# A change to a kernel

A Trainium2 kernel in raw Bass. Each change is traced through the code before it is run; then its result is given, and at the end why.

## The inputs

The reference program's inputs, by name, type and shape:

~~~text
L0_attn_x: float32 [8, 256, 128]
L0_attn_Wq: float32 [128, 128]
L0_attn_bq: float32 [128]
L0_attn_Wk: float32 [128, 128]
L0_attn_bk: float32 [128]
L0_attn_Wv: float32 [128, 128]
L0_attn_bv: float32 [128]
L0_attn_Wo: float32 [128, 128]
L0_attn_bo: float32 [128]
L0_ffn_wg: float32 [64, 128]
L0_ffn_shared_w1: float32 [768, 128]
L0_ffn_shared_w2: float32 [128, 384]
L0_ffn_expert_w1: float32 [64, 768, 128]
L0_ffn_expert_w2: float32 [64, 128, 384]
L1_attn_Wq: float32 [4, 128, 128]
L1_attn_bq: float32 [4, 128]
L1_attn_Wk: float32 [4, 128, 128]
L1_attn_bk: float32 [4, 128]
L1_attn_Wv: float32 [4, 128, 128]
L1_attn_bv: float32 [4, 128]
L1_attn_Wo: float32 [4, 128, 128]
L1_attn_bo: float32 [4, 128]
L1_attn_W1: float32 [4, 128, 512]
L1_attn_b1: float32 [4, 512]
L1_attn_W2: float32 [4, 512, 128]
L1_attn_b2: float32 [4, 128]
L1_attn_ln1_s: float32 [4, 128]
L1_attn_ln1_b: float32 [4, 128]
L1_attn_ln2_s: float32 [4, 128]
L1_attn_ln2_b: float32 [4, 128]
L1_attn_lnf_s: float32 [128]
L1_attn_lnf_b: float32 [128]
L1_ffn_w_router: float32 [128]
L1_ffn_w_block: float32 [128, 128]
~~~

## The kernel

This version passes the check below. Parts that the changes do not touch are left out, as marked.

~~~python
from contextlib import ExitStack
import numpy as np
import concourse.bass as bass
from concourse import mybir
ALU = mybir.AluOpType
ACT = mybir.ActivationFunctionType
AX = mybir.AxisListType
F32 = mybir.dt.float32
F16 = mybir.dt.float16
I32 = mybir.dt.int32
U32 = mybir.dt.uint32
P = 128
D = 128
BATCH, SEQ = 8, 256
TOK = BATCH * SEQ
TILES = TOK // P
GT = 4
GROUP = GT * P
GROUPS = TOK // GROUP
HEADS, DH = 16, 8
# ... lines 21 to 26 left out
LAYERS, FF = 4, 512
FFB = FF // P
# ... lines 29 to 42 left out
C_BEFORE = C_PE + 2 * D
# ... lines 44 to 73 left out
        self.eng, self.sem, self.n, self.off = eng, sem, 0, 0
# ... lines 75 to 87 left out
def program(nc, cst, xt0, xr0, l0w, l0p, l0r, bo0, l0s, ew, l1w, l1p, l1r, fin_r, mod_w, out):
    with ExitStack() as ctx:
# ... lines 90 to 92 left out
        def sem(name):
            if name not in sems:
                sems[name] = ctx.enter_context(nc.semaphore(name))
            return sems[name]
# ... lines 97 to 99 left out
        C = sb("consts", [C_ALL])
# ... lines 101 to 125 left out
        A = carve([("xt", (TOK,), F32), ("w", (4 * P,), F32), ("z", (2, GT, 2 * D), F32), ("kp", (2, GT, D), F32),
# ... lines 127 to 139 left out
        NORMS = {"first": (0, 0), "combine": (0, GROUPS), "final": (0, 2 * GROUPS),
                 "norm1": (1, 0), "second": (1, GROUPS * LAYERS), "norm2": (2, 0), "last": (2, GROUPS * LAYERS)}
# ... lines 142 to 147 left out
        rstd = sb("rstd", [6, GT])
# ... lines 149 to 173 left out
        B = carve([("h", (GROUPS, GT, D), F32), ("ht", (GROUPS, GROUP), F32), ("q", (GROUPS, GROUP), F32),
                   ("z", (GROUPS, GT * Z), F32), ("kp", (GROUPS, GT, D), F32), ("eq", (2, GROUP), F32),
# ... lines 176 to 178 left out
        late = [B["kp"][:, m] for m in range(GROUPS)] + [B["eq"][:, m] for m in range(2)]
        late = [(a if len(a.shape) == 2 else a.rearrange("p i d -> p (i d)")) for a in late]
        layer_cols = sb("layer_cols", [LAYERS, LP])
        bq_up = sb("bq_up", [LAYERS])
# ... lines 183 to 199 left out
        def tiles(buf, g):
            return buf[:, GT * g:GT * (g + 1)]
# ... lines 202 to 205 left out
        def norm_stats(v, ch, kind, n, g, src, shifted=False):
            s = 2 * NORMS[kind][0] + g % 2
            for i in range(GT):
                k = ch.did(v.bn_stats(stats[:, s, i, :], src[:, i, :]))
            ch.after(k)
            v.sem_inc(sem("steps"))
            for i in range(GT):
                k = ch.did(v.bn_aggr(mv[:, s, i, :], stats[:, s, i, :]))
            ch.after(k)
            if shifted or kind in ("first", "second", "last"):
                v.tensor_scalar(neg_mean[:, s, :], mv[:, s, :, 0], -1.0, None, ALU.mult)
            v.tensor_scalar(veps[:, s, :], mv[:, s, :, 1], EPS_LN, None, ALU.add).then_inc(
                sem(f"var{NORMS[kind][0]}_ready"), 1)
        def norm_rstd(pool, kind, n, g):
            which, before = NORMS[kind]
            s = 2 * which + g % 2
            pool.wait_ge(sem(f"var{which}_ready"), before + n + 1)
            pool.tensor_tensor(rstd[:, s, :], veps[:, s, :], minus_half[:], ALU.pow).then_inc(
                sem(f"rstd{which}_ready"), 1)
        def norm_shift(pool, kind, n, g):
            which, before = NORMS[kind]
            s = 2 * which + g % 2
# ... lines 228 to 245 stand in the diff
        LAG = 2
        FIRST, REST = range(0, 3), range(3, RB)
        def tiles_at(buf, g):
            return buf[:, bass.ds(g * GT, GT), :]
        flat_ring = ring[:].rearrange("p j n -> p (j n)")
        w_qkv, w_o = flat_ring[:, 0:3 * P], flat_ring[:, 3 * P:4 * P]
        w_up, w_down = flat_ring[:, 4 * P:8 * P], flat_ring[:, 8 * P:12 * P]
        at = LW
        lrows = flat_ring[:, at:at + 4 * LAYERS * D].rearrange("p (l n) -> p l n", l=LAYERS)
        at += 4 * LAYERS * D
        mod_sb, fin_rows = flat_ring[:, at:at + 2 * D], flat_ring[:, at + 2 * D:at + 4 * D]
        at += 4 * D
        scores = flat_ring[:, at:at + 2 * GROUP].rearrange("p (s n) -> p s n", s=2)
        at += 2 * GROUP
        at_spare = at
        spare = [hidden[:].rearrange("p a n -> p (a n)")[:, TOPK * D * k:TOPK * D * (k + 1)] for k in range(4)]
        spare += [flat_ring[:, at + TOPK * D * k:at + TOPK * D * (k + 1)] for k in range(4)]
        spare += [arena[:, at_relu + TOPK * D * k:at_relu + TOPK * D * (k + 1)] for k in range(6)]
        spare += [gates[:].rearrange("p i e -> p (i e)"), logits[:].rearrange("p i e -> p (i e)")]
        def returned_in(i):
            experts = 16 * NE // RING
            if i < 2:
# ... lines 268 to 279 left out
        x2, state, plus = x1, shared, x1t[:].rearrange("p (i d) -> p i d", d=D)
        ITEMS = GROUPS * LAYERS
        def pipeline(eng, fill, slot, tail, body=None):
            fill()
            with eng.Fori(1, LAYERS) as l:
# ... lines 285 to 290 left out
            slot(ITEMS - 1, ITEMS - 1, 1)
            tail()
        def item(k, back):
            return 0 <= k - back < ITEMS
# ... lines 295 to 322 left out
        def key_value_parts(g, odd, t):
            out = A["kvp"][:, g % 2, t, :].rearrange("p (e o h d) -> p o e h d", o=2, h=HEADS, d=DH)[:, odd]
            kp = A["kp"][:, g % 2, t, :].rearrange("p (h d) -> p h d", d=DH)
            val = A["z"][:, g % 2, t, D:2 * D].rearrange("p (e o h) -> p o e h", o=2, h=HEADS)[:, odd]
            return (out, kp.unsqueeze(1).to_broadcast([P, DH // 2, HEADS, DH]),
# ... lines 328 to 334 left out
        def _(sp):
# ... lines 336 to 353 left out
            for g in range(GROUPS):
                sp.wait_ge(sem("x1_ready"), g + 1)
                sp.dma_start(rows[:, GT * g:GT * g + GT, 0:D], tiles(x1, g)).then_inc(sem("rows_out"), 16)
                if g:
                    sp.wait_ge(sem("gates_ready"), g)
                    sp.dma_start(rows[:, GT * (g - 1):GT * g, D:ROUTED], tiles(gates, g - 1)).then_inc(sem("rows_out"), 16)
            sp.wait_ge(sem("gates_ready"), GROUPS)
            sp.dma_start(rows[:, GT * (GROUPS - 1):, D:ROUTED], tiles(gates, GROUPS - 1)).then_inc(sem("rows_out"), 16)
# ... lines 362 to 364 left out
            sp.wait_ge(sem("rows_mm"), NE + LAG - 1)
            sp.dma_start(w_qkv, l1w[0][:, 0:3 * P]).then_inc(sem("second_xt_then_qkv_in"), 16)
            sp.dma_start(layer_cols[:], l1p).then_inc(sem("cols_in"), 16)
            sp.dma_start(lrows, l1r.rearrange("l a d -> l (a d)").partition_broadcast(P)).then_inc(sem("rows_in"), 16)
            sp.dma_start(w_o, l1w[0][:, 3 * P:4 * P]).then_inc(sem("wo_then_o_in"), 16)
            mine = returned_dram.rearrange("(i p k) d -> i p (k d)", p=P, k=TOPK)
            for u in range(BACK):
                sp.wait_ge(sem(f"scattered{u}"), 16 * RB * len(range(u, NEG, BACK)))
            for i in range(TILES):
                sp.dma_start(spare[i], mine[i]).then_inc(returned_in(i)[0], 16)
            sp.dma_start(w_up, l1w[0][:, 4 * P:8 * P]).then_inc(sem("xt_then_up_in"), 16)
            sp.dma_start(w_down, l1w[0][:, 8 * P:12 * P]).then_inc(sem("sw_then_down_in"), 16)
            sp.dma_start(mod_sb, mod_w).then_inc(sem("l0p_then_mod_in"), 16)
            sp.dma_start(fin_rows, fin_r.rearrange("a d -> (a d)").partition_broadcast(P)).then_inc(sem("xr_then_fin_in"), 16)
            with sp.Fori(1, LAYERS) as l:
                w = l1w[bass.ds(l, 1)].rearrange("a p n -> (a p) n")
                sp.wait_ge(sem("kv1_mm"), 2 * GROUPS * l)
                sp.dma_start(w_qkv, w[:, 0:3 * P]).then_inc(sem("second_xt_then_qkv_in"), 16)
                sp.wait_ge(sem("out1_mm"), GROUPS * l)
                sp.dma_start(w_o, w[:, 3 * P:4 * P]).then_inc(sem("wo_then_o_in"), 16)
                sp.wait_ge(sem("up_mm"), FFB * GROUPS * l)
                sp.dma_start(w_up, w[:, 4 * P:8 * P]).then_inc(sem("xt_then_up_in"), 16)
# ... lines 387 to 393 stand in the diff
        def _(pe):
            cum, ones = C[:, C_CUM:C_CUM + P], C[:, C_ONES:C_ONES + P]
            tile_of = lambda t: slice(P * t, P * t + P)
            def project_first(g):
                if g == 1:
                    pe.wait_ge(sem("second_xt_then_qkv_in"), 16)
                if g == 2:
                    pe.wait_ge(sem("xt_then_up_in"), 16)
                if g:
                    pe.wait_ge(sem("q_parts"), g)
                if g >= 2:
                    pe.wait_ge(sem("rden_ready"), g - 1)
                if g >= 3:
                    pe.wait_ge(sem("logits_ready"), g - 2)
                pe.matmul(bank[0][:], w0[:, W_Q:W_Q + P], cols(xt, g), start=True, stop=True).then_inc(sem("q_mm_then_score_mm"), 1)
                for h in range(2):
                    if g:
                        pe.wait_ge(sem("z0_ready"), 2 * (g - 1) + h + 1)
                    if g >= 2 and h == 0:
                        pe.wait_ge(sem("inv_den_ready"), g - 1)
                    if g >= 3 and h == 1:
                        pe.wait_ge(sem("x1t_ready"), g - 2)
# ... lines 416 to 420 left out
            def sum_keys(g):
# ... lines 422 to 425 left out
                for t in range(GT):
                    if t % 2:
                        pe.matmul(to[:, tile_of(t)], A["kp"][:, g % 2, t - 1, :], ones, start=True, stop=False)
                    mm = pe.matmul(to[:, tile_of(t)], A["kp"][:, g % 2, t, :], cum, start=(t % 2 == 0), stop=True)
# ... lines 430 to 442 left out
            def first_state(g):
# ... lines 444 to 447 left out
                for b in range(2):
                    mm = pe.matmul(bank[1][:, P * b:P * b + P], A["kp"][:, g % 2, 2 * b, :],
# ... lines 450 to 536 left out
            def shared_hidden(g, f):
# ... lines 538 to 549 left out
                up, plain = hidden_banks(m)
                pe.matmul(bank[up][:], sw1[:, P * (FB + f):P * (FB + f) + P], cols(x1t, g), start=True, stop=True)
# ... lines 552 to 671 left out
            for n in range(NE):
                Q, j = n // EG, n % EG
                if n >= LAG:
                    done = expert_result(n - LAG)
                if j == 0 and Q >= 2:
                    done = turn_results(Q - 2, 1)
                elif j in (1, 2) and Q < NEG - 1:
                    done = turn_inputs(Q + 1, j - 1)
                elif j == 3 and Q >= 1:
                    done = turn_results(Q - 1, 0)
                if n:
                    done.then_inc(sem("rows_mm"), 1)
# ... lines 684 to 722 left out
            def turn(src, b, done):
                for t in range(GT):
                    mm = pe.transpose(bank[b][:, P * t:P * t + P], src[:, t, :], ident)
                mm.then_inc(sem(done), 1)
# ... lines 727 to 751 left out
            def sum_kv(n, k, g):
# ... lines 753 to 755 left out
                elif k >= 2:
                    pe.wait_ge(sem("x_ready"), n + 2 if k < ITEMS - 1 else ITEMS + 1)
                for t in range(GT):
                    mm = pe.matmul(bank[5][:, (D + 1) * (t // 2):(D + 1) * (t // 2 + 1)], B["kp"][:, g, t, :],
# ... lines 760 to 762 left out
                pe.wait_ge(sem("kvm_ready"), n + 1)
                if k >= 2:
                    pe.wait_ge(sem("relu_ready"), FFB * (n - 1))
                for t in range(GT):
                    mm = pe.matmul(bank[6 + t // 2][:, (D + HEADS) * (t % 2):(D + HEADS) * (t % 2 + 1)],
                                   B["q"][:, g, P * t:P * t + P], kvm(g)[:, t // 2, :], start=True, stop=True)
                mm.then_inc(sem("num_mm"), 1)
            def turn_attention(n, k, g):
                pe.wait_ge(sem("an1_ready"), n + 1)
                if k >= 1:
                    pe.wait_ge(sem("at_ready"), n)
                turn(B["h"][:, g], 1, "turned2")
            def output(n, k, g, l):
                pe.wait_ge(sem("wo_then_o_in"), 16 * (l + 2))
                pe.wait_ge(sem("at_ready"), n + 1)
                if k < 2:
                    pe.wait_ge(sem("q1_ready"), n + 1)
                elif k < ITEMS - 1:
                    pe.wait_ge(sem("q1_ready"), n + 2)
                else:
                    pe.wait_ge(sem("mid_ready"), n)
                for t in range(GT):
                    mm = pe.matmul(bank[2][:, P * t:P * t + P], B["ht"][:, g, P * t:P * t + P], w_o,
                                   start=True, stop=True)
                mm.then_inc(sem("out1_mm"), 1)
            def turn_norm2(n, k, g):
                pe.wait_ge(sem("h2_ready"), n + 1)
                if k == 0:
                    pe.wait_ge(sem("ht_ready"), n + 2)
                elif k < ITEMS - 2:
                    pe.wait_ge(sem("ht_ready"), n + 3)
                else:
                    pe.wait_ge(sem("h2t_ready"), n)
                turn(B["h"][:, g], 0, "turned3")
            def up(n, k, g, l):
                pe.wait_ge(sem("xt_then_up_in"), 16 * (l + 2))
                pe.wait_ge(sem("h2t_ready"), n + 1)
                for f in range(FFB):
                    if k >= ITEMS - 2 and (f < 2 or k == ITEMS - 1):
                        pe.wait_ge(sem("relu_ready"), FFB * (n - 1) + f + 1)
                    elif f == 0:
                        pe.wait_ge(sem("z_ready"), 2 * (n + (3 if k else 2)))
                    elif f == 2:
                        pe.wait_ge(sem("an1_ready"), n + 2)
                    pe.matmul(bank[(3, 4, 6, 7)[f]][:], w_up[:, P * f:P * f + P], B["ht"][:, g], start=True,
                              stop=True).then_inc(sem("up_mm"), 1)
            def down(n, k, g, l):
                pe.wait_ge(sem("sw_then_down_in"), 16 * (l + 2))
                pe.wait_ge(sem("relu_ready"), FFB * (n + 1))
                if k < ITEMS - 2:
                    pe.wait_ge(sem("kvm_ready"), n + 3)
                else:
                    pe.wait_ge(sem("x_ready"), GROUPS + n)
                for t in range(GT):
                    for f in range(FFB):
                        mm = pe.matmul(bank[5][:, P * t:P * t + P],
                                       B["relu"][:, g % 2, f, P * t:P * t + P], w_down[:, P * f:P * f + P],
                                       start=(f == 0), stop=(f == FFB - 1))
                mm.then_inc(sem("down_mm"), 1)
            def turn_x3(g):
# ... lines 823 to 825 left out
                else:
                    pe.wait_ge(sem("at_ready"), ITEMS)
                turn(state[:, GT * g:GT * g + GT], 1, "turned_x3")
            def score(g):
                if g == 0:
                    pe.wait_ge(sem("l0p_then_mod_in"), 48)
                    pe.wait_ge(sem("mid_ready"), ITEMS)
# ... lines 833 to 842 left out
            def transform(g):
                if g:
                    pe.wait_ge(sem("gelu_ready"), g)
                else:
                    pe.wait_ge(sem("h2t_ready"), ITEMS)
                for t in range(GT):
                    mm = pe.matmul(bank[0][:, P * t:P * t + P], B["ht"][:, g, P * t:P * t + P], mod_sb[:, P:2 * P],
                                   start=True, stop=True)
                mm.then_inc(sem("block_mm"), 1)
            def slot(t, k, l):
                g = k % GROUPS
                sum_kv(t - 1, k - 1, (g - 1) % GROUPS)
                turn_norm1(t, k, g)
                attend(t - 1, k - 1, (g - 1) % GROUPS)
                project(t, k, g, layer_of(l, k, 0))
                turn_attention(t - 1, k - 1, (g - 1) % GROUPS)
                turn_norm2(t - 2, k - 2, (g - 2) % GROUPS)
                down(t - 3, k - 3, (g - 3) % GROUPS, layer_of(l, k, 3))
                output(t - 1, k - 1, (g - 1) % GROUPS, layer_of(l, k, 1))
                up(t - 2, k - 2, (g - 2) % GROUPS, layer_of(l, k, 2))
            def tail():
                last, g = ITEMS - 1, GROUPS - 1
                sum_kv(last, last, g)
                attend(last, last, g)
                down(last - 2, last - 2, g - 2, LAYERS - 1)
                turn_attention(last, last, g)
# ... lines 869 to 881 stand in the diff
                    score(f)
                    transform(f)
                    own_scores(f)
                turn_x3(3)
                score(3)
                own_scores(3)
                transform(3)
            def sum_rows(i, b, t):
                landed, count = returned_in(i)
                pe.wait_ge(landed, count)
                for k in range(TOPK):
                    mm = pe.matmul(bank[b][:, tile_of(t)], ident, spare[i][:, D * k:D * k + D], start=(k == 0),
                                   stop=(k == TOPK - 1))
                mm.then_inc(sem("rows_summed"), 1)
            def fill():
                sum_rows(3, 0, 3)
                sum_rows(GT + 2, 6, 2)
                sum_rows(GT + 3, 6, 3)
                sum_rows(2 * GT, 1, 0)
                sum_rows(2 * GT + 1, 1, 1)
                turn_norm1(0, 0, 0)
                project(0, 0, 0, 0)
# ... lines 904 to 913 left out
                turn_norm2(0, 0, 0)
# ... lines 915 to 918 left out
                up(0, 0, 0, 0)
# ... lines 920 to 925 left out
        def _(act):
# ... lines 927 to 952 left out
            def keep_logits(g):
                act.wait_ge(sem("logits_mm"), g + 1)
                act.activation(tiles(logits, g), bank3(0, NE), ACT.Copy).then_inc(sem("logits_ready"), 1)
            def exp_gates(g):
# ... lines 957 to 961 left out
                act.activation(tiles(best_exp, g), tiles(best_exp, g), ACT.Exp).then_inc(sem("best_exp_ready"), 1)
# ... lines 963 to 985 left out
            for g in range(GROUPS):
# ... lines 987 to 989 left out
                if g:
                    norm_apply_scalar(act, "first", g - 1, g - 1, A["xs"], tiles(x1, g - 1), "x1_ready")
# ... lines 992 to 1012 left out
            norm_apply_scalar(act, "first", GROUPS - 1, GROUPS - 1, A["xs"], tiles(x1, GROUPS - 1), "x1_ready")
# ... lines 1014 to 1068 left out
            def norm2_columns(n, g, l):
                act.wait_ge(sem("turned3"), n + 1)
                act.sem_inc(sem("steps"))
                act.activation(B["ht"][:, g], bank[0][:], ACT.Identity, bias=layer_col(l, 4),
                               scale=layer_col(l, 3)).then_inc(sem("h2t_ready"), 1)
            def relus(n, g, l, which=range(FFB)):
                for f in which:
                    act.wait_ge(sem("up_mm"), FFB * n + f + 1)
                    act.sem_inc(sem("steps"))
                    act.activation(B["relu"][:, g % 2, f], bank[(3, 4, 6, 7)[f]][:], ACT.Relu,
                                   bias=layer_col(l, 5 + f)).then_inc(sem("relu_ready"), 1)
            def apply_second(g):
                norm_apply_scalar(act, "second", g, g, B["h"][:, g], tiles(state, g), "x3_ready")
            def keep_x3t(g):
                act.wait_ge(sem("turned_x3"), g + 1)
                act.activation(B["ht"][:, g], bank[1][:], ACT.Copy).then_inc(sem("x3t_ready"), 1)
# ... lines 1085 to 1091 left out
                act.activation(own_s[:, GT * g:GT * g + GT], bank3(1)[:, :, 0], ACT.Copy).then_inc(sem("own_ready"), 1)
            def gelu(g):
                act.wait_ge(sem("block_mm"), g + 1)
                act.activation(B["q"][:, g].rearrange("p (i d) -> p i d", d=D), bank3(0),
                               ACT.Gelu_apprx_tanh).then_inc(sem("gelu_ready"), 1)
            def twice(g):
                act.activation(B["kp"][:, g], tiles(state, g), ACT.Copy, scale=2.0).then_inc(sem("twice_ready"), 1)
            def slot(t, k, l):
                g = k % GROUPS
                if item(k, 0):
                    norm1_columns(t, g, layer_of(l, k, 0))
                    exp_q(t, k, g, layer_of(l, k, 0))
                if item(k, 1):
                    attention_columns(t - 1, (g - 1) % GROUPS)
                if item(k, 2):
                    norm2_columns(t - 2, (g - 2) % GROUPS, layer_of(l, k, 2))
                if item(k, 0):
                    exp_k(t, k, g)
                if item(k, 2):
                    relus(t - 2, (g - 2) % GROUPS, layer_of(l, k, 2))
            def tail():
                last, g = ITEMS - 1, GROUPS - 1
# ... lines 1114 to 1130 stand in the diff
                twice(1)
                keep_x3t(2)
                apply_second(3)
                keep_scores(2)
                gelu(2)
                keep_own(2)
                twice(2)
                keep_x3t(3)
                keep_scores(3)
# ... lines 1140 to 1147 stand in the diff
                norm_apply_scalar(act, "norm1", g, g, tiles(state, g), B["h"][:, g], "h1_ready")
            def fill():
                act.activation(B["ek"][:, 0, 0, 0:1], minus_one[:], ACT.Exp)
                norm1_columns(0, 0, 0)
                exp_q(0, 0, 0, 0)
                begin_x(1)
                exp_k(0, 0, 0)
                apply_norm1(1)
                attention_columns(0, 0)
                norm1_columns(1, 1, 0)
                begin_x(2)
                exp_q(1, 1, 1, 0)
                exp_k(1, 1, 1)
                norm2_columns(0, 0, 0)
                apply_norm1(2)
                relus(0, 0, 0, (0, 1))
                begin_x(3)
                relus(0, 0, 0, (2, 3))
                attention_columns(1, 1)
                norm1_columns(2, 2, 0)
                exp_q(2, 2, 2, 0)
                exp_k(2, 2, 2)
# ... lines 1170 to 1173 left out
        def _(pool):
# ... lines 1175 to 1185 left out
            def key_values(g, odd, which):
                for t in which:
                    pool.tensor_tensor(*key_value_parts(g, odd, t), ALU.mult).then_inc(sem("kvp_ready"), 1)
            def add_bias(g):
# ... lines 1190 to 1192 left out
                pool.tensor_tensor(tiles(xr, g), tiles(xr, g), bo_bc[:].unsqueeze(1).to_broadcast([P, GT, D]),
# ... lines 1194 to 1197 left out
            for g in range(GROUPS):
                if g:
                    norm_rstd(pool, "first", g - 1, g - 1)
# ... lines 1201 to 1208 left out
            norm_rstd(pool, "first", GROUPS - 1, GROUPS - 1)
# ... lines 1210 to 1251 left out
            def add_bo(n, g, l):
                pool.wait_ge(sem("h1_ready"), n + 1)
                pool.sem_inc(sem("steps"))
                pool.tensor_tensor(tiles(plus, g), tiles(state, g), row_of(l, 2), ALU.add).then_inc(sem("plus_bo"), 1)
            def add_b2(n, g, l):
                pool.wait_ge(sem("mid_ready"), n + 1)
                pool.sem_inc(sem("steps"))
                pool.tensor_tensor(tiles(plus, g), tiles(state, g), row_of(l, 3), ALU.add).then_inc(sem("plus_b2"), 1)
            def scale_shift_early(kind, g):
                norm_rstd(pool, kind, g, g)
                norm_shift(pool, kind, g, g)
            def fill():
                norm_rstd(pool, "combine", 0, 0)
                norm_rstd(pool, "norm1", 0, 0)
# ... lines 1266 to 1270 left out
                norm_rstd(pool, "norm2", 0, 0)
# ... lines 1272 to 1279 left out
            def slot(t, k, l):
                g = k % GROUPS
                add_bo(t, g, layer_of(l, k, 0))
                add_b2(t - 2, (g - 2) % GROUPS, layer_of(l, k, 2))
                norm_rstd(pool, "norm2", t - 2, g - 2)
                if item(k, -1):
                    norm_rstd(pool, "norm1", t + 1, g + 1)
                if k == ITEMS - 1:
                    norm_rstd(pool, "final", 0, 0)
                    add_last_bias(3)
            def add_last_bias(g):
                pool.wait_ge(sem("xr_then_fin_in"), 32)
                pool.wait_ge(sem("x_ready"), g + 1)
                pool.tensor_tensor(tiles(x2, g), tiles(x2, g), fin_rows[:, D:2 * D].unsqueeze(1).to_broadcast([P, GT, D]),
                                   ALU.add).then_inc(sem("plus_lnf"), 1)
            def scale_shift(kind, done, f):
                if f >= 2:
                    pool.wait_ge(sem(done), f - 1)
                norm_rstd(pool, kind, f, f)
                norm_shift(pool, kind, f, f)
            def add_x3(f):
                pool.wait_ge(sem("gelu_ready"), f + 1)
                pool.tensor_tensor(B["q"][:, f], B["q"][:, f], tiles(state, f).rearrange("p i d -> p (i d)"),
                                   ALU.add).then_inc(sem("processed_ready"), 1)
            def tail():
# ... lines 1305 to 1312 stand in the diff
                norm_rstd(pool, "final", 2, 2)
                scale_shift("second", "x3_ready", 2)
                add_x3(0)
                norm_rstd(pool, "final", 3, 3)
# ... lines 1317 to 1324 stand in the diff
            pool.wait_ge(sem("rows_in"), 16)
            pipeline(pool, fill, slot, tail)
        @block.vector
        def _(v):
            ch = Chain(v, sem("vector_step"))
            v.wait_ge(sem("l0p_then_mod_in"), 32)
            ch.after(ch.did(v.tensor_scalar(kv_bias[:, 0:D], kv_bias[:, 0:D], 1.0, None, ALU.add)))
            def add_kv_bias(g):
                if g >= 2:
                    v.wait_ge(sem("kvp_ready"), products_done(g - 2, 1))
                    v.wait_ge(sem("state0_mm"), g - 1)
                for h in range(2):
                    v.wait_ge(sem("kv_mm"), 2 * g + h + 1)
                    v.tensor_tensor(A["z"][:, g % 2, 2 * h:2 * h + 2, :],
                                    bank[1 + h][:].rearrange("p (i n) -> p i n", i=2),
                                    kv_bias[:].unsqueeze(1).to_broadcast([P, 2, 2 * D]), ALU.add).then_inc(
                        sem("z0_ready"), 1)
            def query(g):
                v.wait_ge(sem("q_parts"), g + 1)
                if g >= 2:
                    v.wait_ge(sem("sums_mm"), 5 * (g - 1))
                v.scalar_tensor_tensor(A["q"][:, g % 2], A["eq"], 1.0, A["rq"], ALU.min, ALU.add).then_inc(
                    sem("q0_ready"), 1)
            def key(g):
# ... lines 1349 to 1352 left out
                v.scalar_tensor_tensor(A["kp"][:, g % 2], A["ek"], 1.0, A["z"][:, g % 2, :, 0:D], ALU.min,
# ... lines 1354 to 1380 left out
            def first_residual(g):
# ... lines 1382 to 1385 left out
                v.tensor_tensor(A["xs"], bank3(7 if g < GROUPS - 1 else 1), tiles(xr, g), ALU.add).then_inc(sem("xs_ready"), 1)
                v.wait_ge(sem("xs_ready"), g + 1)
                norm_stats(v, ch, "first", g, g, A["xs"])
            def best_of(g):
# ... lines 1390 to 1393 left out
                v.tensor_scalar(minus_top[:, GT * g:GT * g + GT], tiles(best8, g)[:, :, 0], -1.0, None, ALU.mult)
                v.tensor_tensor(tiles(best_exp, g), tiles(best8, g), tiles(best8, g)[:, :, 0:1].to_broadcast([P, GT, TOPK]),
# ... lines 1396 to 1417 left out
            def invert_sums(g):
                v.wait_ge(sem("best_exp_ready"), g + 1)
                ch.after(ch.did(v.tensor_reduce(top_sum[:, GT * g:GT * g + GT], tiles(best_exp, g), AX.X, ALU.add)))
# ... lines 1421 to 1605 left out
            def add_base(g):
                if g < SOON:
                    v.wait_ge(sem("shared_ready"), g + 1)
                    rows = tiles(shared, g)
# ... lines 1610 to 1612 left out
                v.tensor_tensor(tiles(shared, g), rows, tiles(x1, g), ALU.add).then_inc(sem("base_ready"), 1)
# ... lines 1614 to 1622 left out
            H = B["h"]
# ... lines 1624 to 1626 left out
            def add_rows(g, first, count):
# ... lines 1628 to 1631 left out
                return ch.did(v.tensor_tensor(H[:, g, first:first + count, :], rows[:, :, 0:D], rows[:, :, D:2 * D], ALU.add))
# ... lines 1633 to 1636 left out
            def add_to_base(g, first, count, rows):
                return ch.did(v.tensor_tensor(H[:, g, first:first + count], rows,
                                              tiles(shared, g)[:, first:first + count], ALU.add))
            def collect_first(k):
                v.wait_ge(sem("base_ready"), 1)
                ch.after(k)
                add_to_base(0, 0, 3, H[:, 0, 0:3])
                v.wait_ge(sem("rows_summed"), 1)
                ch.after(add_to_base(0, 3, 1, bank3(0)[:, 3:4]))
                norm_stats(v, ch, "combine", 0, 0, H[:, 0])
            def collect_second(k):
                v.wait_ge(sem("base_ready"), 2)
                ch.after(k)
                add_to_base(1, 0, 2, H[:, 1, 0:2])
                v.wait_ge(sem("rows_summed"), 3)
                ch.after(add_to_base(1, 2, 2, bank3(6)[:, 2:4]))
                norm_stats(v, ch, "combine", 1, 1, H[:, 1], shifted=True)
# ... lines 1654 to 1661 left out
            def combine_stats(g, k):
                ch.after(k)
                norm_stats(v, ch, "combine", g, g, H[:, g], shifted=True)
            def begin_state(g):
                if g == 0:
                    norm_apply(v, "combine", g, g, H[:, g], tiles(x2, g), "x2_ready")
                v.wait_ge(sem("x2_ready"), g + 1)
                for h in range(2):
                    ins = v.scalar_tensor_tensor(state[:, GT * g + 2 * h:GT * g + 2 * h + 2, :],
# ... lines 1671 to 1684 left out
            def features_k(n, g):
                v.wait_ge(sem("ek_ready"), n + 1)
                v.scalar_tensor_tensor(B["kp"][:, g], B["ek"][:, g % 2], 1.0, zrow(g)[:, :, 0:D], ALU.min,
# ... lines 1688 to 1695 left out
            def divide(n, g):
# ... lines 1697 to 1704 left out
                for h in range(2):
                    ins = v.tensor_tensor(
                        H[:, g, 2 * h:2 * h + 2, :].rearrange("p i (h d) -> p i h d", d=DH),
# ... lines 1708 to 1710 left out
            def residual1(n, g):
                v.wait_ge(sem("out1_mm"), n + 1)
                v.wait_ge(sem("plus_bo"), n + 1)
                v.tensor_tensor(tiles(state, g), bank3(2), tiles(plus, g), ALU.add).then_inc(sem("mid_ready"), 1)
            def residual2(n, g):
                v.wait_ge(sem("down_mm"), n + 1)
                v.wait_ge(sem("plus_b2"), n + 1)
                v.tensor_tensor(tiles(state, g), bank3(5), tiles(plus, g), ALU.add).then_inc(sem("x_ready"), 1)
            def stats_final(f):
                v.wait_ge(sem("x_ready"), ITEMS + f + 1)
                norm_stats(v, ch, "final", f, f, tiles(state, f))
            def scale_final(g):
                b = 2 * NORMS["final"][0] + g % 2
                if g == 0:
                    v.wait_ge(sem("xr_then_fin_in"), 32)
                for t in range(GT):
                    k = ch.did(v.scalar_tensor_tensor(H[:, g, t, :], tiles(state, g)[:, t, :], mv[:, b, t, 0:1],
                                                      fin_rows[:, 0:D], ALU.subtract, ALU.mult))
                return k
            def shift_final(g, scaled):
                b = 2 * NORMS["final"][0] + g % 2
                v.wait_ge(sem("rstd0_ready"), NORMS["final"][1] + g + 1)
                v.wait_ge(sem("plus_lnf"), g + 1)
                ch.after(scaled)
                for t in range(GT):
                    k = ch.did(v.scalar_tensor_tensor(H[:, g, t, :], H[:, g, t, :], rstd[:, b, t:t + 1],
                                                      tiles(x2, g)[:, t, :], ALU.mult, ALU.add))
                return k
            def stats_second(g, shifted):
                if g >= 2:
                    v.wait_ge(sem(SHIFTS["second"][0]), SHIFTS["second"][1] + g - 1)
                ch.after(shifted)
                norm_stats(v, ch, "second", g, g, H[:, g])
            before = C[:, C_BEFORE:C_BEFORE + 2 * SEQ].rearrange("p (h n) -> p h n", h=2)
            junk = B["ek"].rearrange("p s i d -> p (s i d)")
            def choose(g):
                v.wait_ge(sem("own_ready"), g + 1)
                for t in range(GT):
                    i = GT * g + t
                    k = ch.did(v.scalar_tensor_tensor(junk[:, SEQ * t:SEQ * t + SEQ],
                                                      scores[:, g % 2, SEQ * (t // 2):SEQ * (t // 2 + 1)],
                                                      own_s[:, i:i + 1], before[:, t % 2, :], ALU.subtract, ALU.is_gt,
                                                      accum_out=place_s[:, i:i + 1]))
                ch.after(k)
                gs = slice(GT * g, GT * g + GT)
                v.tensor_scalar(chosen_m[:, gs], place_s[:, gs], float(KEEP), None, ALU.is_lt).then_inc(sem("chosen"), 1)
            def blend(g):
                v.wait_ge(sem("processed_ready"), g + 1)
                v.wait_ge(sem("twice_ready"), g + 1)
                v.wait_ge(sem("chosen"), g + 1)
                if g >= 2:
                    v.wait_ge(sem("shift_last"), g - 1)
                gl = B["q"][:, g].rearrange("p (i d) -> p i d", d=D)
                for t in range(GT):
                    i = GT * g + t
                    k = ch.did(v.copy_predicated(B["kp"][:, g, t, :], chosen_m[:, i:i + 1].bitcast(U32).to_broadcast([P, D]),
                                                 gl[:, t, :]))
                ch.after(k)
                norm_stats(v, ch, "last", g, g, B["kp"][:, g])
            def stats_norm1(n, g, shifted=False):
                v.wait_ge(sem("x_ready"), n + 1)
                norm_stats(v, ch, "norm1", n, g, tiles(state, g), shifted)
            def apply_norm1(n, g):
                norm_apply(v, "norm1", n, g, tiles(state, g), H[:, g], "h1_ready")
            def apply_norm2(n, g):
                norm_apply(v, "norm2", n, g, tiles(state, g), H[:, g], "h2_ready")
            def fill():
                late_product(FB * SOON + 4)
                add_base(SOON)
                late_product(FB * SOON + 5)
                add_tiles(0, 0, 2)
                collect_first(add_tiles(0, 2, 1))
                add_tiles(1, 0, 1)
                begin_state(0)
                stats_norm1(0, 0)
                k = add_tiles(1, 1, 1)
                apply_norm1(0, 0)
                collect_second(k)
                add_base(SOON + 1)
                features(0, 0, 0)
                features_k(0, 0)
                begin_state(1)
                stats_norm1(1, 1, shifted=True)
                mask_kv(0, 0)
                k = collect_third()
                divide(0, 0)
                combine_stats(2, k)
                residual1(0, 0)
                stats_norm2(0, 0)
                apply_norm2(0, 0)
                features(1, 1, 0)
                features_k(1, 1)
                begin_state(2)
                stats_norm1(2, 2, shifted=True)
# ... lines 1805 to 1810 left out
                stats_norm1(3, 3, shifted=True)
                features(2, 2, 0)
                features_k(2, 2)
            def slot(t, k, l):
                g = k % GROUPS
                mask_kv(t - 1, (g - 1) % GROUPS)
                stats_norm2(t - 2, (g - 2) % GROUPS)
                divide(t - 1, (g - 1) % GROUPS)
                apply_norm2(t - 2, (g - 2) % GROUPS)
                features(t, g, layer_of(l, k, 0))
                features_k(t, g)
                residual2(t - 3, (g - 3) % GROUPS)
                if item(k, -1):
                    stats_norm1(t + 1, (g + 1) % GROUPS)
                if k == ITEMS - 1:
                    stats_final(0)
                residual1(t - 1, (g - 1) % GROUPS)
                if item(k, -1):
                    apply_norm1(t + 1, (g + 1) % GROUPS)
            def stats_norm2(n, g):
                v.wait_ge(sem("mid_ready"), n + 1)
                norm_stats(v, ch, "norm2", n, g, tiles(state, g))
            def tail():
                last, g = ITEMS - 1, GROUPS - 1
                mask_kv(last, g)
# ... lines 1836 to 1848 stand in the diff
                stats_final(2)
                shifted = shift_final(2, scale_final(2))
                stats_second(2, shifted)
                choose(0)
                residual2(last, g)
                stats_final(3)
                shifted = shift_final(3, scale_final(3))
                stats_second(3, shifted)
                blend(0)
# ... lines 1858 to 1863 stand in the diff
                v.memset(zrow(g)[:, :, 2 * D:Z], 1.0)
            v.wait_ge(sem("cols_in"), 16)
            v.wait_ge(sem("rows_in"), 16)
            v.tensor_scalar(bq_up[:], layer_cols[:, :, 0], 1.0, None, ALU.add)
            ch.after(ch.did(v.tensor_scalar(lrows[:, :, 0:D], lrows[:, :, 0:D], 1.0, None, ALU.add)))
            steps = GROUPS * (2 * 2 * GT + 1 + 3)
            def body(l):
                if l is None:
                    ch.end_loop(LAYERS - 1)
                else:
                    ch.loop(l - 1, steps)
            pipeline(v, fill, slot, tail, body)
def pack(inputs):
    a = {k: np.asarray(v) for k, v in inputs.items()}
    c = np.ascontiguousarray
    x = a["L0_attn_x"].reshape(TOK, D)
    by_value = lambda m: m.reshape(-1, HEADS, DH).transpose(0, 2, 1).reshape(-1, D)
    wv, bv = by_value(a["L0_attn_Wv"].T), by_value(a["L0_attn_bv"])[0]
    wo = a["L0_attn_Wo"].T.reshape(HEADS, DH, D).transpose(1, 0, 2).reshape(D, D)
    sw2 = a["L0_ffn_shared_w2"].T.reshape(FB, P, D).transpose(1, 0, 2).reshape(P, FB * D)
    w1 = a["L0_ffn_expert_w1"].transpose(0, 2, 1)
    w2 = a["L0_ffn_expert_w2"].transpose(0, 2, 1).reshape(NE, FB, P, D).transpose(0, 2, 1, 3).reshape(NE, P, FB * D)
    lw2 = a["L1_attn_W2"].reshape(LAYERS, FFB, P, D).transpose(0, 2, 1, 3).reshape(LAYERS, P, FFB * D)
    b1 = a["L1_attn_b1"].reshape(LAYERS, FFB, P).transpose(0, 2, 1)
# ... lines 1888 to 1905 left out
def kernel(**inputs):
# ... lines 1907 to 1910 left out
    aps = [nc.dram_tensor(k, v.shape, mybir.dt.from_np(v.dtype), kind="ExternalInput").ap() for k, v in arrays.items()]
    out = nc.dram_tensor("out", (P, TILES, D), F32, kind="ExternalOutput").ap()
# ... lines 1913 to 1916 left out
~~~

## The check

Each version is built for the chip and then run in the instruction-level simulator with its race detector on. The run must end, and the outputs must be finite and agree with the reference within bounds. A version can fail by a data race, a semaphore race, a deadlock, NaN or inf, wrong values, a read of memory that it has not written, or a refusal by the build. The simulator fills memory that was never written with NaN and refuses most reads of bytes that still belong to an earlier tile. The race detector takes semaphore waits and drains, with what follows from them, as order. Queue order serves between TensorE's matmuls and transposes, except in the row-tile case below; on another engine it does not order a compute instruction's write after an earlier compute instruction's read, whatever the distance. It also counts as data races, when nothing orders them, two engines on one PSUM bank and 32-partition quadrant, reads included; two matmuls from different row tiles of one tiling mode into one bank and quadrant; and two Pool instructions in which different Q7 cores both read or both write the same 16 partitions, the cores being counted from each operand's start partition. A wait on an engine's compute instruction covers its earlier compute instructions. Most reads of SBUF or PSUM bytes last written under another tensor's name are refused, padding included.

## Change 1, to the kernel above

~~~diff
--- before.py
+++ after.py
@@ -228,18 +228,18 @@
             pool.wait_ge(sem(f"rstd{which}_ready"), before + n + 1)
             pool.tensor_tensor(shift[:, s, :], neg_mean[:, s, :], rstd[:, s, :], ALU.mult).then_inc(
                 sem(SHIFTS[kind][0]), 1)
-        def norm_apply_scalar(act, kind, n, g, src, dst, done):
+        def norm_apply_scalar(act, kind, n, g, src, dst, done, which=range(GT)):
             s = 2 * NORMS[kind][0] + g % 2
             act.wait_ge(sem(SHIFTS[kind][0]), SHIFTS[kind][1] + n + 1)
-            for i in range(GT):
+            for i in which:
                 ins = act.activation(dst[:, i, :], src[:, i, :], ACT.Identity, bias=shift[:, s, i:i + 1],
                                      scale=rstd[:, s, i:i + 1])
             ins.then_inc(sem(done), 1)
-        def norm_apply(v, kind, n, g, src, dst, done):
-            which, before = NORMS[kind]
-            s = 2 * which + g % 2
-            v.wait_ge(sem(f"rstd{which}_ready"), before + n + 1)
-            for i in range(GT):
+        def norm_apply(v, kind, n, g, src, dst, done, which=range(GT)):
+            norm, before = NORMS[kind]
+            s = 2 * norm + g % 2
+            v.wait_ge(sem(f"rstd{norm}_ready"), before + n + 1)
+            for i in which:
                 ins = v.tensor_scalar(dst[:, i, :], src[:, i, :], mv[:, s, i, 0:1], rstd[:, s, i:i + 1],
                                       ALU.subtract, ALU.mult)
             ins.then_inc(sem(done), 1)
@@ -387,7 +387,7 @@
                 sp.wait_ge(sem("down_mm"), GROUPS * l)
                 sp.dma_start(w_down, w[:, 8 * P:12 * P]).then_inc(sem("sw_then_down_in"), 16)
             for g in range(GROUPS):
-                sp.wait_ge(sem("out_ready"), g + 1)
+                sp.wait_ge(sem("out_ready"), g + 1 + g // (GROUPS - 1))
                 sp.dma_start(tiles(out, g), B["h"][:, g]).then_inc(sem("out_done"), 16)
             sp.wait_ge(sem("out_done"), 16 * GROUPS)
         @block.tensor
@@ -869,13 +869,13 @@
                 turn_norm2(last - 1, last - 1, g - 1)
                 output(last, last, g, LAYERS - 1)
                 up(last - 1, last - 1, g - 1, LAYERS - 1)
+                turn_norm2(last, last, g)
                 down(last - 1, last - 1, g - 1, LAYERS - 1)
+                up(last, last, g, LAYERS - 1)
                 turn_x3(0)
-                turn_norm2(last, last, g)
                 score(0)
-                up(last, last, g, LAYERS - 1)
+                down(last, last, g, LAYERS - 1)
                 own_scores(0)
-                down(last, last, g, LAYERS - 1)
                 transform(0)
                 for f in (1, 2):
                     turn_x3(f)
@@ -1114,17 +1114,17 @@
                 attention_columns(last, g)
                 norm2_columns(last - 1, g - 1, LAYERS - 1)
                 relus(last - 1, g - 1, LAYERS - 1)
+                norm2_columns(last, g, LAYERS - 1)
                 apply_second(0)
+                relus(last, g, LAYERS - 1)
                 keep_x3t(0)
-                norm2_columns(last, g, LAYERS - 1)
                 keep_scores(0)
-                relus(last, g, LAYERS - 1)
+                apply_second(1)
                 keep_own(0)
-                apply_second(1)
                 gelu(0)
                 twice(0)
+                keep_x3t(1)
                 apply_second(2)
-                keep_x3t(1)
                 keep_scores(1)
                 gelu(1)
                 keep_own(1)
@@ -1140,8 +1140,9 @@
                 keep_own(3)
                 gelu(3)
                 twice(3)
-                for f in range(GROUPS):
+                for f in range(GROUPS - 1):
                     norm_apply_scalar(act, "last", f, f, B["kp"][:, f], B["h"][:, f], "out_ready")
+                norm_apply_scalar(act, "last", g, g, B["kp"][:, g], B["h"][:, g], "out_ready", range(GT // 2))
             def begin_x(g):
                 norm_apply_scalar(act, "combine", g, g, B["h"][:, g], tiles(x2, g), "x2_ready")
             def apply_norm1(g):
@@ -1305,8 +1306,8 @@
                 last, g = ITEMS - 1, GROUPS - 1
                 norm_rstd(pool, "norm2", last - 1, g - 1)
                 add_b2(last - 1, g - 1, LAYERS - 1)
+                norm_rstd(pool, "norm2", last, g)
                 scale_shift("second", "x3_ready", 0)
-                norm_rstd(pool, "norm2", last, g)
                 add_b2(last, g, LAYERS - 1)
                 norm_rstd(pool, "final", 1, 1)
                 scale_shift("second", "x3_ready", 1)
@@ -1317,8 +1318,10 @@
                 scale_shift("second", "x3_ready", 3)
                 add_x3(1)
                 scale_shift("last", "out_ready", 0)
+                pool.wait_ge(sem("var2_ready"), NORMS["last"][1] + 2)
                 add_x3(2)
                 scale_shift("last", "out_ready", 1)
+                pool.wait_ge(sem("var2_ready"), NORMS["last"][1] + 3)
                 add_x3(3)
                 scale_shift("last", "out_ready", 2)
                 scale_shift("last", "out_ready", 3)
@@ -1836,13 +1839,14 @@
                 stats_norm2(last - 1, g - 1)
                 divide(last, g)
                 norm_apply(v, "norm2", last - 1, g - 1, tiles(state, g - 1), H[:, g - 1], "h2_ready")
-                shifted = shift_final(0, scale_final(0))
-                stats_second(0, shifted)
+                scaled = scale_final(0)
                 residual2(last - 2, g - 2)
                 residual1(last, g)
                 stats_norm2(last, g)
+                shifted = shift_final(0, scaled)
+                norm_apply(v, "norm2", last, g, tiles(state, g), H[:, g], "h2_ready")
+                stats_second(0, shifted)
                 stats_final(1)
-                norm_apply(v, "norm2", last, g, tiles(state, g), H[:, g], "h2_ready")
                 shifted = shift_final(1, scale_final(1))
                 residual2(last - 1, g - 1)
                 stats_second(1, shifted)
@@ -1858,6 +1862,7 @@
                 for f in range(1, GROUPS):
                     choose(f)
                     blend(f)
+                norm_apply(v, "last", g, g, B["kp"][:, g], H[:, g], "out_ready", range(GT // 2, GT))
             for u in range(BACK):
                 v.wait_ge(sem(f"scattered{u}"), 16 * RB * len(range(u, NEG, BACK)))
             for g in range(GROUPS):
~~~

### Trace

1. The hunks in order.
- `norm_apply_scalar` and `norm_apply` gain `which=range(GT)`. The local `which` of `norm_apply` becomes `norm`. Slot arithmetic is unchanged.
- SP output loop: the wait on `out_ready` becomes `g + 1 + g // (GROUPS - 1)`.
- PE tail: `turn_norm2(last)` (bank 0), `up(last)` (banks 3, 4, 6, 7) and `down(last)` (bank 5) move earlier.
- ACT tail: `norm2_columns(last)`, `relus(last)`, `apply_second(1)` and `keep_x3t(1)` move earlier.
- ACT end: last-norm groups 0 to 2 in full; group 3 only tiles 0 and 1, into `B["h"][:, 3]`.
- Pool tail: `norm_rstd` norm2 last moves before `scale_shift("second", ..., 0)`. Two waits on `var2_ready` are added.
- Vector tail: `shift_final(0)` is split from `scale_final(0)`, and norm2 last is applied earlier.
- Vector end: tiles 2 and 3 of last-norm group 3, with an increment of `out_ready`.

2. Helpers. With the default, `for i in which` gives 0..3 as before. In `norm_apply` the slot is `s = 2 * norm + g % 2` and the wait is `rstd{norm}_ready`, so the rename shadows nothing. For `range(2, 4)`, `ins` is tile 3's instruction and one increment follows. This place holds.

3. Does the moved PE/ACT/Pool/Vector order form a cycle? Here last = 15.
- PE `output(15)` gives `out1_mm` 16, so Vector `residual1(last, g)` and `stats_norm2(last, g)` run and `var2_ready` reaches 16.
- Pool has passed `add_b2(14)` (`mid_ready` 15) and gives `rstd2_ready` 16 before it waits on var1 for second 0.
- Vector `shift_final(0, scaled)` needs rstd0 final 0 and `plus_lnf` 1. Pool issues the former in its last slot, and `add_last_bias(3)` is there too; earlier biases are left out.
- Vector then applies norm2 last, giving `h2_ready` 16, and only then `stats_second(0)`. Pool's new order matches this.
- PE `turn_norm2(15)` needs `h2_ready` 16 and `h2t_ready` 15; the latter comes from ACT `norm2_columns(14)`, which read bank 0.
- `down(14)` needs `relu_ready` 60 and `x_ready` 18, which `residual2(13)` supplies.
- `up(15)` needs `h2t_ready` 16 and `relu_ready` 57..60. ACT has `norm2_columns(last)` ahead of `apply_second(0)`.
- `turn_x3(0)` is followed by ACT `keep_x3t(0)`, which sits after `relus(last)`; PE has already issued `up(15)`.
- `down(15)` needs `relu_ready` 64 and `x_ready` 19. The latter is `residual2(14)`, after `shift_final(1)`, whose rstd comes from Pool's final 1, after second 0 and `add_b2(15)`.
No cycle appears in the printed waits.

4. Do the moved PE writes clash in PSUM? `score(0)` now follows `up(15)`, and its bank is in left-out lines. It waits on `mid_ready` 16, but its bank cannot be read from the page. `turn_norm2(15)` into bank 0 follows ACT's read, as `h2t_ready` 15 shows. `down(15)` into bank 5 waits for `x_ready` 19, so Vector's read of `down(14)` is over. `up(15)` waits per `f` on the relus that read each bank. Nothing printed clashes.

5. Does norm2 last overwrite `H[:, 3]` under a reader? PE `turn_attention(15)` read it, and `residual1` waited for `out1_mm` 16, a later PE instruction. The Trainium skill's TensorE page states that matmuls start and complete in program order, so that read is over. `scale_final(0)` writes `H[:, 0]`, and the instructions put between it and `shift_final` do not touch that; `ch.after(scaled)` still orders the pair.

6. ACT `keep_x3t(1)` before `apply_second(2)`: it waits `turned_x3` 2, which PE issues after `transform(0)`. `turn_x3(1)` reads state group 1, written by `apply_second(1)`, which is earlier on ACT. Its other waits are left out. `apply_second(2)` is not needed for it.

7. New Pool waits. The base for "last" is 16, so they are 18 and 19. 18 is `blend(1)`, which needs `processed_ready` 2, and `add_x3(1)` is already issued. 19 is `blend(2)`, which needs `processed_ready` 3 and `shift_last` 1; both precede it on Pool. `blend(3)` needs `processed_ready` 4 and `shift_last` 2, both also issued first. These only tighten the order.

8. Now `out_ready`. Increments: ACT after group 0, group 1, group 2, and half of group 3; Vector after the other half of group 3. Total 5. SP waits: g=0 for 1, g=1 for 2, g=2 for 2+1+0 = 3, g=3 for 3+1+1 = 5. The last is met only by all five. Can the Vector increment be one of the first three?
- Vector's apply waits `rstd{norm}_ready` >= 16 + 3 + 1 = 20.
- Pool gives that in `scale_shift("last", "out_ready", 3)`, after `pool.wait_ge(sem(done), f - 1)`, that is `out_ready` >= 2. Vector has not incremented yet at that point, so 2 means ACT groups 0 and 1. The SP waits for 1 and 2 are therefore sound.
- For ACT group 2, ACT waits for `shift_last` 3, which Pool issued in f = 2. Nothing between that shift and rstd 20 waits for ACT's four activations or for `out_ready` 3.
- `blend(3)`, whose statistics feed rstd 20, waits for `processed_ready` 4, `twice_ready` 4, `chosen` 4 and `shift_last` 2. ACT's `twice(3)` precedes the group 2 apply, so `twice_ready` gives no cover for it.

9. Followed through: with `out_ready` at 2, ACT may be inside group 2 while Vector finishes tiles 2 and 3 of group 3 and increments to 3. SP's `sp.wait_ge(sem("out_ready"), 3)` is then met by Vector, and `sp.dma_start(tiles(out, 2), B["h"][:, 2])` may read what ACT still writes. The skill's architecture page says engines run in parallel and synchronize only through semaphores, so relative speed is no order. The wait can be met by different increments from two engines that are not ordered with each other.

10. The Vector end operands: `mv` slot 5 was last written by `blend(3)`'s statistics, covered through `var2_ready` and rstd 20. `rstd` slot 5's earlier reader, ACT group 1, is covered by `out_ready` >= 2. The ACT and Vector halves of `H[:, 3]` are disjoint. These are legal SBUF operands.

11. Weighing: no deadlock and no earlier clash shows in printed lines. The one fault is SP's wait for 3 on `out_ready`, where ACT's group 2 and Vector's half of group 3 compete. On a usual schedule values may still be right, but the detector goes by order. The data race on `H[:, 2]` is a consequence of the same ambiguous wait, so a semaphore race is the likely first report.

Verdict before the run: it fails with a semaphore race (chance of passing: 6 in 100).

### Result

The version failed with a semaphore race.

~~~text
SemaphoreRace: DVE (I-6796) increments semaphore 135:out_ready from 3 to 4 and is not ordered after SP (I-286)'s wait for it >= 3, which can be met by Activation (I-3996) (incremented it to 3) and also by this update: on hardware the wait may pass after either.
~~~

## Trying a fix

Step 9 found it: SP (I-286) waits for `out_ready` >= 3 for group 2. Activation (I-3996) made it 3, while DVE (I-6796), Vector's half of group 3, made it 4 without order after either. Vector must first wait for Activation's third increment.

~~~diff
--- before.py
+++ after.py
@@ -1863,4 +1863,5 @@
                     choose(f)
                     blend(f)
+                v.wait_ge(sem("out_ready"), GROUPS - 1)
                 norm_apply(v, "last", g, g, B["kp"][:, g], H[:, g], "out_ready", range(GT // 2, GT))
             for u in range(BACK):
~~~

Before Vector's increment, only Activation raises `out_ready`, so Vector's wait for 3 puts that increment after the three that SP counts. SP's 5 still covers both halves, which stay unordered with each other. Activation's group 2 needs `shift_last` 3, available without Vector's last apply, so no cycle arises. Pool's waits for 1 and 2 remain sound. The main risk is a second fault in left-out lines around the moved tail work; it weighs little. Chance of passing: 87 in 100.

The patched version passed the check.

The pass confirms that ordering Vector's increment after Activation's third one removes the race, and no second fault showed; the patched version was not run on a chip. It cures the fault with more order than the data needs: Vector's tiles 2 and 3 of group 3 no longer overlap Activation's group 2, though they touch disjoint tiles. A separate count for Vector's half would keep that overlap. Both halves of group 3 may still overlap.

## Why change 1 failed

The rule behind the message: an increment that a wait for at least a count did not count is safe when it is ordered after the wait, or after the increments that the wait counted. Vector's increment was ordered after neither. Before the change, ACT made all four increments in sequence, so each was ordered after those that an earlier wait counted.

A chip can be harmed: engines run in parallel and synchronize only through semaphores, as the Trainium skill's architecture page states, so the DMA could send unfinished rows of group 2. That order was not run.

The trace in hindsight. Step 8 decided it, and it holds: SP's counts 1, 2, 3 and 5, five increments, and Pool's `out_ready` >= 2 as the closest cover for Vector's increment. Step 9, which also holds, carried it to the wait that the message names. The message alone says nothing of the bank of `score(0)` in step 4 or the left-out waits in steps 3 and 6, but the patched version keeps those moves unchanged, so its pass shows no fault there. The data race on `H[:, 2]` named in step 9 is a consequence of the same fault and is gone with it.

To carry over. When part of a counted series moves to a second engine on the same semaphore, check for each smaller wait whether the new engine's increment could be the one that meets it; raising only the last wait does not protect the earlier ones.
